# A change to a kernel

A Trainium2 kernel in raw Bass. Each change is traced through the code before it is run; then its result is given, and at the end why.

## The inputs

From the reference program:

~~~python
kernel_name = 'mk_perceiver_d1_seqx_r4_670a15'
~~~

The reference program's inputs, by name, type and shape:

~~~text
x: float32 [4, 256, 256]
ctx_1024: float32 [4, 4096, 256]
L0_xattn_w1_w: float32 [256, 256]
L0_xattn_w1_b: float32 [256]
L0_xattn_w2_w: float32 [256, 512]
L0_xattn_w2_b: float32 [256]
L0_attn_q_w: float32 [256, 256]
L0_attn_q_b: float32 [256]
L0_attn_k_w: float32 [256, 256]
L0_attn_k_b: float32 [256]
L0_attn_v_w: float32 [256, 256]
L0_attn_v_b: float32 [256]
L0_attn_o_w: float32 [256, 256]
L0_attn_o_b: float32 [256]
L0_ffn_gate_w: float32 [8, 256]
L0_ffn_wg: float32 [8, 1024, 256]
L0_ffn_wu: float32 [8, 1024, 256]
L0_ffn_wd: float32 [8, 256, 1024]
~~~

## The kernel

This version passes the check below. Parts that the changes do not touch are left out, as marked.

~~~python
import concourse.bass as bass
from concourse import mybir
from contextlib import ExitStack
F32 = mybir.dt.float32
I32 = mybir.dt.int32
ALU = mybir.AluOpType
ACT = mybir.ActivationFunctionType
X_AXIS = mybir.AxisListType.X
P = 128
BATCH, NTOK, D = 4, 256, 256
KEYS = 4096
TOK = BATCH * NTOK
TILES = TOK // P
TPB = NTOK // P
DC = D // P
KT = KEYS // P
BANK = 512
TPG = BANK // P
# ... lines 19 to 27 stand in the diff
NMAT = 3
MATGROUPS = MAT // BANK
SLOT_TILES = (TOK * TOPK + E * (P - 1)) // P
SLOTS = SLOT_TILES * P
EPS = 1e-5
LOWEST = -3.0e38
MASKED = -1.0e30
FIRST = 1
EPB = E // BATCH
def perceiver(nc, x, ctx, w1_w, w1_b, w2_w, w2_b, q_w, q_b, k_w, k_b, v_w, v_b, o_w, o_b,
              gate_w, wg, wu, wd, out):
    stack = ExitStack()
    with stack:
        def sb(name, cols, dt=F32):
            return stack.enter_context(nc.sbuf_tensor(name, [P, cols], dt))
        def sem(name):
            return stack.enter_context(nc.semaphore(name))
        wt_dram = nc.dram_tensor("turned_weights", [E, P, NMAT * MAT], F32).ap()
        xg_dram = nc.dram_tensor("rows_by_expert", [SLOTS, D], F32).ap()
        yg_dram = nc.dram_tensor("results_by_expert", [SLOTS, D], F32).ap()
        region_a = sb("region_a", 2 * KT * D)
        region_s = sb("region_s", TPB * KEYS)
        region_w = sb("region_w", 4 * MAT)
        def cut(region, widths):
            at, parts = 0, []
            for w in widths:
                parts.append(region[:, at:at + w])
                at += w
            assert at <= region.shape[1], (at, region.shape)
            return parts
        ctx_sb = [region_a[:, n * KT * D:(n + 1) * KT * D].rearrange("p (t d) -> p t d", t=KT) for n in range(2)]
        scores = [region_s[:, n * KEYS:(n + 1) * KEYS] for n in range(TPB)]
        w_nat0, w_nat1, w_turn0, w_turn1 = cut(region_w, [MAT] * 4)
        w_nat, w_turn = [w_nat0, w_nat1], [w_turn0, w_turn1]
        xn_f, xnT_f, w1_nat, w2_nat, q_nat, k_nat, v_nat, o_nat = cut(
# ... lines 63 to 83 stand in the diff
        x3n = x3n_f.rearrange("p (t d) -> p t d", t=TILES)
        x3nT = x3nT_f.rearrange("p (c n) -> p c n", c=DC)
        silu, hid = [silu0, silu1], [hid0, hid1]
        xg0, xg1, xgT0, xgT1, hidT0, hidT1, yt0, yt1 = cut(
            region_w, [D] * 2 + [DC * P] * 2 + [INNER] * 2 + [D] * 2)
        xg, xgT, hidT, yt = [xg0, xg1], [xgT0, xgT1], [hidT0, hidT1], [yt0, yt1]
        y_f = region_a[:, 0:2 * TILES * D]
# ... lines 91 to 93 left out
        bfT_t = sb("bfT", DC * TOK)
        bfT = bfT_t[:, :].rearrange("p (c n) -> p c n", c=DC)
        bf_st = [sb(f"bf_batch{n}", DC * NTOK)[:, :].rearrange("p (c n) -> p c n", c=DC) for n in range(2)]
        ctxT_t = sb("ctxT", 2 * DC * BANK)
        ctxT = ctxT_t[:, :].rearrange("p (r c n) -> p r c n", r=2, c=DC)
        pT_t = sb("probsT", 4 * BANK)
# ... lines 100 to 118 stand in the diff
        eps_c = sb("eps", 1)
        bn = sb("ln_stats", TILES * 6)[:, :].rearrange("p (t s) -> p t s", t=TILES)
# ... lines 121 to 125 left out
        lpart = sb("piece_sums", TPB * PIECES)[:, :].rearrange("p (t c) -> p t c", t=TPB)
        lsum = sb("sums", TPB)
# ... lines 128 to 136 stand in the diff
        lower_i = sb("lower_i", E * E)[:, :].rearrange("p (e f) -> p e f", e=E)
        place = sb("place", TILES * E)[:, :].rearrange("p (t e) -> p t e", t=TILES)
# ... lines 139 to 148 left out
        before = sb("counts_before", TILES * E)[:, :].rearrange("p (t e) -> p t e", t=TILES)
# ... lines 150 to 158 left out
        psum = stack.enter_context(nc.psum_tensor("psum", [P, 8 * BANK], F32))
        bank = [psum[:, n * BANK:(n + 1) * BANK] for n in range(8)]
        consts = sem("consts")
        pool_step = sem("pool_step")
        x_loaded, small_loaded = sem("x_loaded"), sem("small_loaded")
        zero_stored = sem("zero_stored")
        ctx_loaded = [[sem(f"ctx_loaded{n}_{q}") for q in range(4)] for n in range(2)]
        w_loaded = [sem(f"w_loaded{n}") for n in range(2)]
        w_stored = [sem(f"w_stored{n}") for n in range(2)]
        dve_step = sem("dve_step")
        var_ready, sd_ready, xn_ready = sem("var_ready"), sem("sd_ready"), sem("xn_ready")
        setup_done, setup_act, setup_dve = sem("setup_done"), sem("setup_act"), sem("setup_dve")
# ... lines 171 to 173 left out
        scores_done, scores_out = sem("scores_done"), sem("scores_out")
        max_ready, exp_done = sem("max_ready"), sem("exp_done")
        probs_turned, probsT_ready, pv_done = sem("probs_turned"), sem("probsT_ready"), sem("pv_done")
        w_turned, w_out = sem("w_turned"), sem("w_out")
# ... lines 178 to 190 stand in the diff
        slots_ready = sem("slots_ready")
        scattered = sem("scattered")
# ... lines 193 to 198 left out
        hid_turned, hidT_ready = sem("hid_turned"), sem("hidT_ready")
        y_done, y_ready = sem("y_done"), sem("y_ready")
# ... lines 201 to 208 stand in the diff
                 (k_nat.rearrange("p (c n) -> p c n", c=DC), k_w.rearrange("(c p) n -> p c n", p=P)),
                 (v_nat.rearrange("p (c n) -> p c n", c=DC), v_w.rearrange("(c p) n -> p c n", p=P)),
                 (o_nat.rearrange("p (c n) -> p c n", c=DC), o_w.rearrange("(c p) n -> p c n", p=P)),
                 (b1c[:, :], w1_b.rearrange("(c p) -> p c", p=P)),
                 (b2r[:, :], w2_b.rearrange("(a n) -> a n", a=1).broadcast_to([P, D])),
                 (vbr[:, :], v_b.rearrange("(a n) -> a n", a=1).broadcast_to([P, D])),
                 (obr[:, :], o_b.rearrange("(a n) -> a n", a=1).broadcast_to([P, D])),
# ... lines 216 to 231 stand in the diff
            def load_ctx(b, i, n):
                src = ctx[bass.ds(b, 1)].rearrange("a (p t) d -> p (a t) d", p=P)
                for q in range(4):
                    t = slice(q * KT // 4, (q + 1) * KT // 4)
                    sp.dma_start(ctx_sb[n][:, t, :], src[:, t, :]).then_inc(ctx_loaded[n][q], 16)
            def load_piece(b, k):
                e = b * EPB + k // NMAT
                m = k % NMAT
                if k >= 2:
                    sp.wait_ge(w_turned, b * (EPB * NMAT * MATGROUPS) + (k - 1) * MATGROUPS + FIRST)
                else:
                    sp.wait_ge(w_turned, b * (EPB * NMAT * MATGROUPS) + FIRST)
                if m < 2:
                    src = (wg, wu)[m][bass.ds(e, 1)].rearrange("a (c p) n -> p (a c) n", p=P)
                    dst = w_nat[k % 2].rearrange("p (c n) -> p c n", c=IC)
                else:
                    src = wd[bass.ds(e, 1)].rearrange("a (c p) n -> p (a c) n", p=P)
                    dst = w_nat[k % 2].rearrange("p (c n) -> p c n", c=DC)
# ... lines 250 to 279 left out
            def load_tile(j, n, waits):
# ... lines 281 to 284 left out
                rows = wt_dram[bass.ds(e, 1), :, :].rearrange("a p n -> p (a n)")
# ... lines 286 to 297 left out
            for t in range(TILES):
                sp.wait_ge(out_ready, t + 1)
                sp.dma_start(out.rearrange("b (t p) d -> p (b t) d", p=P)[:, t, :], x3n[:, t, :]).then_inc(out_stored, 16)
            sp.wait_ge(out_stored, 16 * TILES)
        @block.gpsimd
        def _(pool):
# ... lines 304 to 319 stand in the diff
                                    pattern=[[1, P]], channel_multiplier=-1).then_inc(consts, 1)
            nc.gpsimd.affine_select(out=lower_i, in_=lower_i, compare_op=ALU.is_gt, fill=0.0, base=0,
                                    pattern=[[1, E], [-1, E]], channel_multiplier=0).then_inc(consts, 1)
            nc.gpsimd.iota(steps[:, :], pattern=[[P, E]], base=0, channel_multiplier=0,
# ... lines 324 to 337 stand in the diff
            pool.wait_ge(setup_act, 11)
            with pool.Fori(0, BATCH // 2) as i:
                pool.wait_ge(scores_done, i * (2 * TPB * CHUNKS) + FIRST)
# ... lines 341 to 357 stand in the diff
                for n in range(TOPK):
                    pool.indirect_dma_start(
                        out=xg_dram, out_offset=bass.IndirectOffsetOnAxis(ap=slot[n][:, t:t + 1], axis=0),
                        in_=x3n[:, t, :], in_offset=None).then_inc(scattered, 16)
            pool.wait_ge(y_stored[0], 16 * ((SLOT_TILES + 1) // 2) + FIRST)
            pool.wait_ge(y_stored[1], 16 * (SLOT_TILES // 2) + FIRST)
            for t in range(TILES):
                for n in range(TOPK):
                    pool.indirect_dma_start(
                        out=y_of[:, n, t, :], out_offset=None,
                        in_=yg_dram, in_offset=bass.IndirectOffsetOnAxis(ap=slot[n][:, t:t + 1], axis=0)).then_inc(gathered[t], 16)
        @block.scalar
        def _(act):
# ... lines 371 to 373 left out
            def copy(dst, src):
                return nc.scalar.activation(dst, src, ACT.Copy)
# ... lines 376 to 379 left out
            for s in range(4):
                act.wait_ge(setup_done, s + 1)
                copy(xnT[:, s // 2, (s % 2) * BANK:(s % 2 + 1) * BANK], bank[s]).then_inc(setup_act, 1)
            act.wait_ge(setup_done, 5)
            copy(w1T, bank[4].rearrange("p (c n) -> p c n", c=DC)).then_inc(setup_act, 1)
            for s in range(2):
                act.wait_ge(setup_done, 6 + s)
                copy(w2T[:, 2 * s:2 * s + 2, :], bank[5 + s].rearrange("p (c n) -> p c n", c=2)).then_inc(setup_act, 1)
            act.wait_ge(b1_scaled, 1)
            for s in range(4):
                act.wait_ge(setup_done, 8 + s)
# ... lines 391 to 406 stand in the diff
                        act.wait_ge(ctx_turned, b * (CHUNKS * DC) + (ch * DC + c + 1))
                        if c == 0:
                            act.wait_ge(scores_done, b * (CHUNKS * TPB) + max(ch - 1, 0) * TPB + FIRST)
                        copy(ctxT[:, ch % 2, c, :], bank[c]).then_inc(ctxT_ready, 1)
                for t in range(TPB):
                    act.wait_ge(max_ready, b * TPB + t + 1)
                    if t == 0:
                        act.wait_ge(o_ready, b * TPB + FIRST)
                    for k in range(PIECES):
                        part = scores[t][:, k * (KEYS // PIECES):(k + 1) * (KEYS // PIECES)]
# ... lines 417 to 463 stand in the diff
                copy(x3nT[:, s // 2, (s % 2) * BANK:(s % 2 + 1) * BANK], bank[s]).then_inc(p3_act, 1)
            act.wait_ge(lm_ready, 1)
            nc.scalar.activation(ex, ex, ACT.Exp).then_inc(gate_exp, 1)
            def tile_silu(j, n):
                for half in range(2):
                    act.wait_ge(g_done, j * 2 + half + 1)
                    if half == 0 and j is not 0:
                        act.wait_ge(hid_ready, j)
                    nc.scalar.activation(silu[n][:, half * BANK:(half + 1) * BANK], bank[half], ACT.Silu).then_inc(silu_ready, 1)
            def tile_hidT(j, n):
                for half in range(2):
                    act.wait_ge(hid_turned, j * 2 + half + 1)
# ... lines 476 to 488 left out
        def _(dve):
            step = [0]
            def then(ins):
                step[0] += 1
                ins.then_inc(dve_step, 1)
                dve.wait_ge(dve_step, step[0])
# ... lines 495 to 518 left out
            with dve.Fori(0, BATCH) as b:
# ... lines 520 to 525 left out
                for ch in range(CHUNKS):
                    for t in range(TPB):
                        dve.wait_ge(scores_done, b * (CHUNKS * TPB) + (ch * TPB + t + 1) + FIRST)
                        nc.vector.tensor_scalar(scores[t][:, ch * BANK:(ch + 1) * BANK], bank[2 + t], 1.0, LOWEST, ALU.mult, ALU.max,
                                                accum_out=cmax[:, t, ch:ch + 1]).then_inc(scores_out, 1)
# ... lines 531 to 556 left out
                for t in range(TPB):
                    dve.wait_ge(o_turned, b * TPB + t + 1)
                    nc.vector.tensor_copy(oT[:, t], bank[7][:, t * D:(t + 1) * D].rearrange("p (c n) -> p c n", c=DC)).then_inc(oT_ready, 1)
                dve.wait_ge(fused_done, b + 1)
                part = xr[:, bass.ds(b * TPB, TPB), :]
                nc.vector.tensor_tensor(part, part, bank[6].rearrange("p (t d) -> p t d", t=TPB), ALU.add).then_inc(x1_ready, 1)
                assert mine[0] == PER
            step[0] += BATCH * PER
# ... lines 565 to 631 stand in the diff
            then(nc.vector.tensor_copy(lo, bank[4][:, 0:TILES * E].rearrange("p (t e) -> p t e", t=TILES)))
            for t in range(TILES):
                other = lo[:, t, :].rearrange("p (a f) -> p a f", a=1).broadcast_to([P, E, E])
                own = lo[:, t, :].rearrange("p (e a) -> p e a", a=1).broadcast_to([P, E, E])
                nc.vector.tensor_tensor(above[:, t], other, own, ALU.is_gt)
                last = nc.vector.tensor_tensor(ties[:, t], other, own, ALU.is_equal)
            then(last)
            flat = "p t e f -> p t (e f)"
# ... lines 640 to 723 left out
        def _(pe):
            def turn(dst, src):
                return nc.tensor.transpose(dst, src, ident[0:src.shape[0], 0:src.shape[0]])
            def turn_tiles(src, s):
                c, half = s // 2, s % 2
                for k in range(TPG):
                    last = turn(bank[s][:, k * P:(k + 1) * P], src[:, half * TPG + k, c * P:(c + 1) * P])
                return last
# ... lines 732 to 767 left out
            with pe.Fori(0, BATCH // 2) as i:
                for n in range(2):
# ... lines 770 to 843 left out
                    for t in range(TPB):
                        pe.wait_ge(oT_ready, b * TPB + t + 1 + FIRST)
# ... lines 846 to 849 left out
            pe.wait_ge(x1_ready, BATCH + FIRST)
            pe.wait_ge(w_out, BATCH * WGR + FIRST)
            for s in range(4):
                if s < 2:
# ... lines 854 to 936 stand in the diff
                if s < 2:
                    pe.wait_ge(xn_ready, 2 * TILES + TPG * (s + 1))
                turn_tiles(x3n, s).then_inc(p3_done, 1)
# ... lines 940 to 946 left out
            rows = chosen.rearrange("p t e -> p (t e)")
# ... lines 948 to 957 left out
            def tile_up(j, n, arrived):
                pe.wait_ge(up_loaded[n], arrived)
                pe.wait_ge(xgT_ready, j + 1)
                for m, done in enumerate((g_done, u_done)):
                    for half in range(2):
# ... lines 963 to 967 left out
                        for c in range(DC):
                            at = m * MAT + c * INNER + half * BANK
# ... lines 970 to 972 left out
            def tile_down(j, n, arrived):
# ... lines 974 to 977 left out
                for half in range(2):
                    for k in range(TPG):
                        at = (half * TPG + k) * P
# ... lines 981 to 1023 left out
~~~

## The check

Each version is built for the chip and then run in the instruction-level simulator with its race detector on. The run must end, and the outputs must be finite and agree with the reference within bounds. A version can fail by a data race, a semaphore race, a deadlock, NaN or inf, wrong values, a read of memory that it has not written, or a refusal by the build. The simulator fills memory that was never written with NaN and refuses most reads of bytes that still belong to an earlier tile. The race detector takes semaphore waits and drains, with what follows from them, as order. Queue order serves between TensorE's matmuls and transposes, except in the row-tile case below; on another engine it does not order a compute instruction's write after an earlier compute instruction's read, whatever the distance. It also counts as data races, when nothing orders them, two engines on one PSUM bank and 32-partition quadrant, reads included; two matmuls from different row tiles of one tiling mode into one bank and quadrant; and two Pool instructions in which different Q7 cores both read or both write the same 16 partitions, the cores being counted from each operand's start partition. A wait on an engine's compute instruction covers its earlier compute instructions. Most reads of SBUF or PSUM bytes last written under another tensor's name are refused, padding included.

## Change 1, to the kernel above

~~~diff
--- before.py
+++ after.py
@@ -19,9 +19,12 @@
 CHUNKS = KEYS // BANK
 PIECES = 4
 HEADS, DH, WIN = 16, 16, 64
-SPAN = P + WIN
-HC = 4
-PADTOK = WIN + NTOK
+HPC = P // DH
+SEEN = [P, P + WIN]
+KEY0 = [0, P - WIN]
+UNITS = [(t, hc) for t in range(2) for hc in range(DC)]
+GROUPS = [HPC * (t + 1) // 4 for t, _ in UNITS]
+GROUP0 = [sum(GROUPS[:u]) for u in range(len(UNITS))]
 E, INNER, TOPK = 8, 1024, 2
 IC = INNER // P
 MAT = D * INNER // P
@@ -63,21 +66,15 @@
             region_s, [TILES * D, DC * TOK, DC * D, DC * 2 * D, DC * D, DC * D, DC * D, DC * D])
         xn = xn_f.rearrange("p (t d) -> p t d", t=TILES)
         xnT = xnT_f.rearrange("p (c n) -> p c n", c=DC)
-        qT_f, kT_f, va_f, vb_f, x2nT_f = cut(
-            region_a, [HC * TOK, HC * BATCH * PADTOK, TILES * D, TILES * D, DC * BATCH * PADTOK])
-        qT = qT_f.rearrange("p (c n) -> p c n", c=HC)
-        kT = kT_f.rearrange("p (c b n) -> p c b n", c=HC, b=BATCH)
-        v_first = va_f.rearrange("p (t d) -> p t d", t=TILES)
-        v_last = vb_f.rearrange("p (t d) -> p t d", t=TILES)
-        x2nT = x2nT_f.rearrange("p (c b n) -> p c b n", c=DC, b=BATCH)
-        x2n_f, sl0, sl1, heads_f = cut(region_s, [TILES * D, HEADS // 2 * SPAN, HEADS // 2 * SPAN, TILES * D])
-        x2n = x2n_f.rearrange("p (t d) -> p t d", t=TILES)
-        local = [s.rearrange("p (j c k) -> p j c k", j=4, c=2) for s in (sl0, sl1)]
-        heads = heads_f.rearrange("p (t d) -> p t d", t=TILES)
-        headsT_f, q_st0, q_st1, k_st0, k_st1 = cut(region_w, [DC * TOK, HC * P, HC * P, HC * SPAN, HC * SPAN])
+        qT_f, kT_f, v_f, x2nT_f, sl0, sl1, sl2, sl3 = cut(region_a, [DC * TOK] * 4 + [HPC * P] * 2 + [HPC * NTOK] * 2)
+        qT, kT, x2nT = [r.rearrange("p (c n) -> p c n", c=DC) for r in (qT_f, kT_f, x2nT_f)]
+        v_tok = v_f.rearrange("p (t d) -> p t d", t=TILES)
+        local = [s.rearrange("p (h k) -> p h k", h=HPC) for s in (sl0, sl1, sl2, sl3)]
+        x2n = cut(region_s, [TILES * D])[0].rearrange("p (t d) -> p t d", t=TILES)
+        headsT_f, q_own0, q_own1, v_own_f = cut(region_w, [DC * TOK, HPC * P, HPC * P, TPB * DC * HPC * P])
         headsT = headsT_f.rearrange("p (c n) -> p c n", c=DC)
-        q_st = [s.rearrange("p (c n) -> p c n", c=HC) for s in (q_st0, q_st1)]
-        k_st = [s.rearrange("p (c n) -> p c n", c=HC) for s in (k_st0, k_st1)]
+        q_own = [s.rearrange("p (h n) -> p h n", h=HPC) for s in (q_own0, q_own1)]
+        v_own = v_own_f.rearrange("p (t c h n) -> p t c h n", t=TPB, c=DC, h=HPC)
         w_up = [region_a[:, n * 2 * MAT:(n + 1) * 2 * MAT] for n in range(2)]
         w_down = [region_a[:, (4 + n) * MAT:(5 + n) * MAT] for n in range(2)]
         x3n_f, x3nT_f, silu0, silu1, hid0, hid1 = cut(region_s, [TILES * D, DC * TOK] + [INNER] * 4)
@@ -100,19 +97,20 @@
         pT = pT_t[:, :].rearrange("p (r k n) -> p r k n", r=4, k=TPG)
         w1T = sb("w1T", DC * D)[:, :].rearrange("p (c n) -> p c n", c=DC)
         w2T = sb("w2T", 2 * DC * D)[:, :].rearrange("p (c n) -> p c n", c=2 * DC)
-        qwT = sb("qwT", DC * HC * P)[:, :].rearrange("p (c n) -> p c n", c=DC)
-        kwT = sb("kwT", DC * HC * P)[:, :].rearrange("p (c n) -> p c n", c=DC)
+        qwT = sb("qwT", DC * D)[:, :].rearrange("p (c n) -> p c n", c=DC)
+        kwT = sb("kwT", DC * D)[:, :].rearrange("p (c n) -> p c n", c=DC)
         vwT = sb("vwT", DC * D)[:, :].rearrange("p (c n) -> p c n", c=DC)
         owT = sb("owT", DC * D)[:, :].rearrange("p (c n) -> p c n", c=DC)
         gwT = sb("gwT", DC * E)[:, :].rearrange("p (c e) -> p c e", c=DC)
         ident = sb("ident", P)
         zeros = sb("zeros", D)
-        mask = sb("mask", TPB * SPAN)[:, :].rearrange("p (t k) -> p t k", t=TPB)
+        mask = [sb(f"mask{t}", SEEN[t]) for t in range(TPB)]
+        head_rows = sb("head_rows", HPC)
         earlier = sb("earlier", P)
         ones = sb("ones", P)
         b1c = sb("b1_cols", DC)
-        qbc = sb("qb_cols", HC)
-        kbc = sb("kb_cols", HC)
+        qbc = sb("qb_cols", DC)
+        kbc = sb("kb_cols", DC)
         b2r = sb("b2_rows", D)
         vbr = sb("vb_rows", D)
         obr = sb("ob_rows", D)
@@ -128,9 +126,9 @@
         linv = sb("inv_sums", TPB)
         o_sb = sb("cross_out", TPB * D)[:, :].rearrange("p (t d) -> p t d", t=TPB)
         oT = sb("cross_outT", TPB * D)[:, :].rearrange("p (t c n) -> p t c n", t=TPB, c=DC)
-        hmax = sb("head_max", 2 * 8)[:, :].rearrange("p (s j c) -> p s j c", s=2, j=4)
-        hsum = sb("head_sum", 2 * HEADS)[:, :].rearrange("p (t h) -> p t h", t=TPB)
-        hinv = sb("head_inv", 2 * HEADS)[:, :].rearrange("p (t h) -> p t h", t=TPB)
+        hmax, hbias, hsum, hinv = [sb(name, len(UNITS) * HPC)[:, :].rearrange("p (u h) -> p u h", u=len(UNITS))
+                                   for name in ("head_max", "head_bias", "head_sum", "head_inv")]
+        pause = sb("pause", 1)
         lo = sb("logits", TILES * E)[:, :].rearrange("p (t e) -> p t e", t=TILES)
         above = sb("above", TILES * E * E)[:, :].rearrange("p (t e f) -> p t e f", t=TILES, e=E)
         ties = sb("ties", TILES * E * E)[:, :].rearrange("p (t e f) -> p t e f", t=TILES, e=E)
@@ -178,13 +176,13 @@
         o_ready, o_turned, oT_ready = sem("o_ready"), sem("o_turned"), sem("oT_ready")
         fused_done, x1_ready = sem("fused_done"), sem("x1_ready")
         p2_done, p2_act, p2_dve = sem("p2_done"), sem("p2_act"), sem("p2_dve")
-        staged = sem("staged")
-        local_done, local_out = sem("local_done"), sem("local_out")
-        centred, local_exp = sem("centred"), sem("local_exp")
-        first_turned, last_turned = sem("first_turned"), sem("last_turned")
-        first_ready, last_ready = sem("first_ready"), sem("last_ready")
-        localpv_done, heads_ready = sem("localpv_done"), sem("heads_ready")
-        p2c_done, p2c_act, x2_ready = sem("p2c_done"), sem("p2c_act"), sem("x2_ready")
+        zeroed = sem("zeroed")
+        q_ready, v_ready = sem("q_ready"), sem("v_ready")
+        local_done, row_max, bias_ready, local_exp = sem("local_done"), sem("row_max"), sem("bias_ready"), sem("local_exp")
+        inv_ready, normed = sem("inv_ready"), sem("normed")
+        local_turned, localT_ready, localpv_done = sem("local_turned"), sem("localT_ready"), sem("localpv_done")
+        heads_ready = sem("heads_ready")
+        p2c_done = sem("p2c_done")
         p3_done, p3_act, logits_out = sem("p3_done"), sem("p3_act"), sem("logits_out")
         lm_ready, gate_exp = sem("lm_ready"), sem("gate_exp_done")
         chosen_ready, ranks_done = sem("chosen_ready"), sem("ranks_done")
@@ -201,8 +199,8 @@
         y_stored = [sem(f"y_stored{n}") for n in range(2)]
         gathered = [sem(f"gathered{n}") for n in range(TILES)]
         out_ready, out_stored = sem("out_ready"), sem("out_stored")
-        rooms = [w_turned, pv_done, scores_done, local_done, o_ready, localpv_done, probs_turned, *w_stored, last_turned,
-                 probsT_ready, scores_out, w_out, x1_ready, oT_ready, local_out, first_ready, last_ready, heads_ready, *y_stored]
+        rooms = [w_turned, pv_done, scores_done, local_done, o_ready, localpv_done, probs_turned, *w_stored, local_turned,
+                 probsT_ready, scores_out, w_out, x1_ready, oT_ready, row_max, localT_ready, heads_ready, *y_stored]
         small = [(w1_nat.rearrange("p (c n) -> p c n", c=DC), w1_w.rearrange("(c p) n -> p c n", p=P)),
                  (w2_nat.rearrange("p (c n) -> p c n", c=DC), w2_w.rearrange("(c p) n -> p c n", p=P)),
                  (q_nat.rearrange("p (c n) -> p c n", c=DC), q_w.rearrange("(c p) n -> p c n", p=P)),
@@ -216,16 +214,13 @@
                  ]
         for c in range(DC):
             small.append((gwT[:, c, :], gate_w[:, c * P:(c + 1) * P].rearrange("e p -> p e")))
-        for j in range(4):
-            small += [(cols[32 * j:32 * j + DH, :], b.rearrange("(c j i) -> j i c", j=4, i=DH)[j])
-                      for cols, b in ((qbc, q_b), (kbc, k_b))]
+        small += [(cols[:, :], b.rearrange("(c p) -> p c", p=P)) for cols, b in ((qbc, q_b), (kbc, k_b))]
         N_SMALL = len(small)
-        N_CONST = 14
+        N_CONST = 11
         block = stack.enter_context(nc.Block())
         @block.sync
         def _(sp):
             sp.dma_start(xr, x.rearrange("b (t p) d -> p (b t) d", p=P)).then_inc(x_loaded, 16)
-            sp.wait_ge(consts, N_CONST)
             for dst, src in small:
                 with nc.allow_non_contiguous_dma(reason="a few small columns, once"):
                     sp.dma_start(dst, src).then_inc(small_loaded, 16)
@@ -304,16 +299,14 @@
             for room in rooms:
                 pool.sem_inc(room, FIRST)
             nc.gpsimd.memset(zeros[:, :], 0.0).then_inc(consts, 1)
-            nc.gpsimd.memset(qbc[:, :], 0.0).then_inc(consts, 1)
-            nc.gpsimd.memset(kbc[:, :], 0.0).then_inc(consts, 1)
-            nc.gpsimd.memset(qwT, 0.0).then_inc(consts, 1)
-            nc.gpsimd.memset(kwT, 0.0).then_inc(consts, 1)
             nc.gpsimd.memset(eps_c[:, :], EPS).then_inc(consts, 1)
             nc.gpsimd.memset(ones[:, :], 1.0).then_inc(consts, 1)
             nc.gpsimd.memset(ident[:, :], 0.0).then_inc(pool_step, 1)
-            nc.gpsimd.memset(mask, 0.0).then_inc(pool_step, 1)
+            nc.gpsimd.memset(mask[0][:, :], 0.0).then_inc(pool_step, 1)
+            nc.gpsimd.memset(mask[1][:, :], 0.0).then_inc(pool_step, 1)
+            nc.gpsimd.memset(head_rows[:, :], 1.0).then_inc(pool_step, 1)
             nc.gpsimd.memset(lower_i, 1.0).then_inc(pool_step, 1)
-            pool.wait_ge(pool_step, 3)
+            pool.wait_ge(pool_step, 5)
             nc.gpsimd.affine_select(out=ident[:, :], in_=ident[:, :], compare_op=ALU.not_equal, fill=1.0, base=0,
                                     pattern=[[-1, P]], channel_multiplier=1).then_inc(consts, 1)
             nc.gpsimd.affine_select(out=earlier[:, :], in_=ones[:, :], compare_op=ALU.is_gt, fill=0.0, base=0,
@@ -324,14 +317,17 @@
                            allow_small_or_imprecise_dtypes=True).then_inc(consts, 1)
             nc.gpsimd.iota(tileno[:, :], pattern=[[1, SLOT_TILES]], base=0, channel_multiplier=0,
                            allow_small_or_imprecise_dtypes=True).then_inc(consts, 1)
-            nc.gpsimd.affine_select(out=mask, in_=mask, compare_op=ALU.is_ge, fill=MASKED, base=0,
-                                    pattern=[[0, TPB], [1, SPAN]], channel_multiplier=-1).then_inc(pool_step, 1)
-            pool.wait_ge(pool_step, 4)
-            nc.gpsimd.affine_select(out=mask, in_=mask, compare_op=ALU.is_ge, fill=MASKED, base=WIN,
-                                    pattern=[[0, TPB], [-1, SPAN]], channel_multiplier=1).then_inc(pool_step, 1)
-            pool.wait_ge(pool_step, 5)
-            nc.gpsimd.affine_select(out=mask[:, 0, :], in_=mask[:, 0, :], compare_op=ALU.is_ge, fill=MASKED, base=-WIN,
-                                    pattern=[[1, SPAN]], channel_multiplier=0).then_inc(consts, 2)
+            for t in range(TPB):
+                nc.gpsimd.affine_select(out=mask[t][:, :], in_=mask[t][:, :], compare_op=ALU.is_ge, fill=MASKED, base=t * P - KEY0[t],
+                                        pattern=[[-1, SEEN[t]]], channel_multiplier=1).then_inc(pool_step, 1)
+            nc.gpsimd.affine_select(out=head_rows[:, :], in_=head_rows[:, :], compare_op=ALU.is_ge, fill=0.0, base=0,
+                                    pattern=[[-DH, HPC]], channel_multiplier=1).then_inc(pool_step, 1)
+            pool.wait_ge(pool_step, 8)
+            for t in range(TPB):
+                nc.gpsimd.affine_select(out=mask[t][:, :], in_=mask[t][:, :], compare_op=ALU.is_ge, fill=MASKED, base=WIN - t * P + KEY0[t],
+                                        pattern=[[1, SEEN[t]]], channel_multiplier=-1).then_inc(consts, 1)
+            nc.gpsimd.affine_select(out=head_rows[:, :], in_=head_rows[:, :], compare_op=ALU.is_ge, fill=0.0, base=DH - 1,
+                                    pattern=[[DH, HPC]], channel_multiplier=-1).then_inc(consts, 1)
             pool.wait_ge(consts, N_CONST)
             pool.dma_start(xg_dram.rearrange("(t p) d -> p t d", p=P),
                            zeros[:, :].rearrange("p (a d) -> p a d", a=1).broadcast_to([P, SLOT_TILES, D])).then_inc(zero_stored, 16)
@@ -341,17 +337,19 @@
                 for n in range(2):
                     nc.gpsimd.tensor_copy(bf_st[n], bfT[:, :, bass.ds(i * (2 * NTOK) + n * NTOK, NTOK)]).then_inc(bf_ready, 1)
             pool.wait_ge(pv_done, BATCH * TPB * CHUNKS + FIRST)
-            nc.gpsimd.memset(x2nT[:, :, :, 0:WIN], 0.0).then_inc(staged, 1)
-            nc.gpsimd.memset(kT[:, :, :, 0:WIN], 0.0).then_inc(staged, 1)
-            pool.wait_ge(p2_act, 4 + 4 * HC)
-            pool.wait_ge(w_stored[0], 16 * E * NMAT // 2 + FIRST)
-            pool.wait_ge(w_stored[1], 16 * E * NMAT // 2 + FIRST)
-            pool.wait_ge(staged, 2)
+            pool.wait_ge(w_turned, BATCH * EPB * NMAT * MATGROUPS + FIRST)
+            for n in range(2):
+                pool.wait_ge(w_stored[n], 16 * E * NMAT // 2 + FIRST)
+            nc.gpsimd.memset(v_own_f, 0.0).then_inc(zeroed, 1)
+            for hc in range(DC):
+                nc.gpsimd.memset(local[DC + hc][:, :, 0:KEY0[1]], 0.0).then_inc(zeroed, 1)
+            pool.wait_ge(p2_act, 4 + 2 * DC)
             with pool.Fori(0, BATCH) as b:
-                pool.wait_ge(local_done, b * (2 * TPB) + FIRST)
-                for t in range(TPB):
-                    nc.gpsimd.tensor_copy(q_st[t], qT[:, :, bass.ds(b * NTOK + t * P, P)]).then_inc(staged, 1)
-                    nc.gpsimd.tensor_copy(k_st[t], kT[:, :, bass.ds(b, 1), t * P:t * P + SPAN].rearrange("p c a n -> p c (a n)")).then_inc(staged, 1)
+                for u, (t, hc) in enumerate(UNITS):
+                    pool.wait_ge(local_done, b * len(UNITS) + max(u - 1, 0) + FIRST)
+                    src = qT[:, hc, bass.ds(b * NTOK + t * P, P)].rearrange("p (a n) -> p a n", a=1).broadcast_to([P, HPC, P])
+                    own = head_rows[:, :].rearrange("p (h a) -> p h a", a=1).broadcast_to([P, HPC, P])
+                    nc.gpsimd.tensor_tensor(q_own[u % 2], src, own, ALU.mult).then_inc(q_ready, 1)
             pool.wait_ge(slots_ready, 1)
             pool.wait_ge(zero_stored, 16)
             for t in range(TILES):
@@ -391,16 +389,9 @@
                 kc, half = s // 2, s % 2
                 nc.scalar.activation(bfT[:, kc, half * BANK:(half + 1) * BANK], bank[(7 + s) % 8], ACT.Identity,
                                      bias=b1c[:, kc:kc + 1], scale=float(D) ** -0.5).then_inc(setup_act, 1)
-            for s, (dst, padded) in enumerate(((qwT, True), (kwT, True), (vwT, False), (owT, False))):
+            for s, dst in enumerate((qwT, kwT, vwT, owT)):
                 act.wait_ge(setup_done, 16 + s)
-                src = bank[(15 + s) % 8]
-                if padded:
-                    for c in range(DC):
-                        last = copy(dst[:, c, :].rearrange("p (h s) -> p h s", s=32)[:, :, 0:DH],
-                                    src[:, c * D:(c + 1) * D].rearrange("p (h i) -> p h i", i=DH))
-                else:
-                    last = copy(dst, src.rearrange("p (c n) -> p c n", c=DC))
-                last.then_inc(setup_act, 1)
+                copy(dst, bank[(15 + s) % 8].rearrange("p (c n) -> p c n", c=DC)).then_inc(setup_act, 1)
             with act.Fori(0, BATCH) as b:
                 for ch in range(CHUNKS):
                     for c in range(DC):
@@ -417,47 +408,45 @@
                         nc.scalar.activation(part, part, ACT.Exp, bias=nmax[:, t:t + 1],
                                              accum_out=lpart[:, t, k:k + 1]).then_inc(exp_done, 1)
             sqrt_of_var(2)
-            act.wait_ge(staged, 2)
             for s in range(4):
                 act.wait_ge(p2_done, s + 1)
-                c, half = s // 2, s % 2
-                copy(x2nT[:, c, 2 * half:2 * half + 2, WIN:PADTOK],
-                     bank[s].rearrange("p (b n) -> p b n", b=2)).then_inc(p2_act, 1)
-            for s in range(4, 4 + 2 * HC):
+                copy(x2nT[:, s // 2, (s % 2) * BANK:(s % 2 + 1) * BANK], bank[s]).then_inc(p2_act, 1)
+            for s in range(4, 4 + 4 * DC):
                 act.wait_ge(p2_done, s + 1)
-                c, half = (s - 4) // 2, s % 2
-                nc.scalar.activation(qT[:, c, half * BANK:(half + 1) * BANK], bank[s % 8], ACT.Identity,
-                                     bias=qbc[:, c:c + 1]).then_inc(p2_act, 1)
-            for s in range(4 + 2 * HC, 4 + 4 * HC):
-                act.wait_ge(p2_done, s + 1)
-                c, half = (s - 4 - 2 * HC) // 2, s % 2
-                nc.scalar.activation(kT[:, c, 2 * half:2 * half + 2, WIN:PADTOK],
-                                     bank[s % 8].rearrange("p (b n) -> p b n", b=2), ACT.Identity,
-                                     bias=kbc[:, c:c + 1]).then_inc(p2_act, 1)
-            with act.Fori(0, BATCH) as b:
-                def local_softmax(n):
-                    act.wait_ge(centred, b * 4 + n + 1)
-                    flat = (sl0, sl1)[n % 2]
-                    nc.scalar.activation(flat, flat, ACT.Exp, scale=float(DH) ** -0.5).then_inc(local_exp, 1)
-                def local_turn(n):
-                    for g in range(2):
-                        act.wait_ge(first_turned, b * 8 + n * 2 + g + 1)
-                        if g == 0:
-                            act.wait_ge(localpv_done, b * 4 + n + FIRST)
-                        copy(pT[:, g], bank[4 + g].rearrange("p (k n) -> p k n", k=4)).then_inc(first_ready, 1)
-                        act.wait_ge(last_turned, b * 8 + n * 2 + g + 1 + FIRST)
-                        copy(pT[0:WIN, 2 + g], bank[6][0:WIN].rearrange("p (k n) -> p k n", k=4)).then_inc(last_ready, 1)
-                local_softmax(0)
-                local_softmax(1)
-                local_turn(0)
-                local_softmax(2)
-                local_turn(1)
-                local_softmax(3)
-                local_turn(2)
-                local_turn(3)
-            for s in range(4):
-                act.wait_ge(p2c_done, s + 1)
-                copy(headsT[:, s // 2, (s % 2) * BANK:(s % 2 + 1) * BANK], bank[s]).then_inc(p2c_act, 1)
+                dst, bias = ((qT, qbc), (kT, kbc))[(s - 4) // (2 * DC)]
+                c, half = (s - 4) // 2 % DC, s % 2
+                nc.scalar.activation(dst[:, c, half * BANK:(half + 1) * BANK], bank[s % 8], ACT.Identity,
+                                     bias=bias[:, c:c + 1]).then_inc(p2_act, 1)
+            def local_softmax(b, u):
+                t = UNITS[u][0]
+                act.wait_ge(bias_ready, b * len(UNITS) + u + 1)
+                for h in range(HPC):
+                    part = local[u][:, h, KEY0[t]:KEY0[t] + SEEN[t]]
+                    last = nc.scalar.activation(part, part, ACT.Exp, bias=hbias[:, u, h:h + 1], scale=float(DH) ** -0.5,
+                                                accum_out=hsum[:, u, h:h + 1])
+                last.then_inc(local_exp, 1)
+            def local_evict(b, u):
+                for g in range(GROUP0[u], GROUP0[u] + GROUPS[u]):
+                    act.wait_ge(local_turned, b * sum(GROUPS) + g + 1 + FIRST)
+                    if g == GROUP0[u]:
+                        act.wait_ge(localpv_done, b * len(UNITS) + u + FIRST)
+                    copy(pT[:, g % 4], bank[4 + g % 2].rearrange("p (k n) -> p k n", k=TPG)).then_inc(localT_ready, 1)
+            def local_batch(b, more):
+                local_evict(b, 0)
+                local_softmax(b, 2)
+                local_evict(b, 1)
+                local_softmax(b, 3)
+                local_evict(b, 2)
+                if more:
+                    local_softmax(b + 1, 0)
+                local_evict(b, 3)
+                if more:
+                    local_softmax(b + 1, 1)
+            local_softmax(0, 0)
+            local_softmax(0, 1)
+            with act.Fori(0, BATCH - 1) as b:
+                local_batch(b, True)
+            local_batch(BATCH - 1, False)
             sqrt_of_var(3)
             for s in range(4):
                 act.wait_ge(p3_done, s + 1)
@@ -565,67 +554,76 @@
             dve.wait_ge(x1_ready, BATCH + FIRST)
             dve.wait_ge(probs_turned, BATCH * TPB * CHUNKS + FIRST)
             layer_norm(x2n, 2)
-            for b in range(BATCH):
-                for part, rows in enumerate((P, WIN)):
-                    s = 4 + 4 * HC + 2 * b + part
-                    dve.wait_ge(p2_done, s + 1)
-                    nc.vector.tensor_tensor((v_first, v_last)[part][0:rows, 2 * b:2 * b + 2, :],
-                                            bank[s % 8][0:rows].rearrange("p (t d) -> p t d", t=2),
-                                            vbr[0:rows, :].rearrange("p (a d) -> p a d", a=1).broadcast_to([rows, 2, D]),
-                                            ALU.add).then_inc(p2_dve, 1)
-            step_at2 = step[0]
-            PER2 = 2 * 4 + 4
-            with dve.Fori(0, BATCH) as b:
-                mine2 = [0]
-                def then_l(ins):
-                    mine2[0] += 1
-                    ins.then_inc(dve_step, 1)
-                    dve.wait_ge(dve_step, b * PER2 + (step_at2 + mine2[0]))
-                def centre(n):
-                    t = n // 2
-                    dve.wait_ge(local_done, b * 4 + n + 1 + FIRST)
-                    dve.wait_ge(last_turned, b * 8 + max(n - 1, 0) * 2 + FIRST)
-                    s = local[n % 2]
-                    psl = psum[:, 0:4 * BANK].rearrange("p (j c k) -> p j c k", j=4, c=2)[:, :, :, 0:SPAN]
-                    for c in range(2):
-                        last = nc.vector.tensor_tensor(s[:, :, c, :], psl[:, :, c, :],
-                                                       mask[:, t:t + 1, :].broadcast_to([P, 4, SPAN]), ALU.add)
-                    last.then_inc(local_out, 1)
-                    dve.wait_ge(local_out, b * 4 + n + 1 + FIRST)
-                    m = hmax[:, n % 2]
-                    then_l(nc.vector.tensor_reduce(m, s, axis=X_AXIS, op=ALU.max))
-                    f = (sl0, sl1)[n % 2].rearrange("p (h k) -> p h k", k=SPAN)
-                    mf = m.rearrange("p j c -> p (j c)").rearrange("p (h a) -> p h a", a=1)
-                    nc.vector.tensor_tensor(f, f, mf.broadcast_to([P, 8, SPAN]), ALU.subtract).then_inc(centred, 1)
-                def sums(n):
-                    t, h = n // 2, n % 2
-                    dve.wait_ge(local_exp, b * 4 + n + 1)
-                    dst = hsum[:, t, 8 * h:8 * h + 8].rearrange("p (c j) -> p j c", c=2)
-                    then_l(nc.vector.tensor_reduce(dst, local[n % 2], axis=X_AXIS, op=ALU.add))
-                def out_heads(t):
-                    then_l(nc.vector.reciprocal(hinv[:, t, :], hsum[:, t, :]))
-                    dve.wait_ge(localpv_done, b * 4 + 2 * t + 2 + FIRST)
-                    inv = hinv[:, t, :].rearrange("p (h a) -> p h a", a=1).broadcast_to([P, HEADS, DH])
-                    nc.vector.tensor_tensor(heads[:, bass.ds(b * TPB + t, 1), :].rearrange("p a (h i) -> p (a h) i", h=HEADS),
-                                            bank[7][:, 0:D].rearrange("p (h i) -> p h i", h=HEADS), inv, ALU.mult).then_inc(heads_ready, 1)
-                centre(0)
-                centre(1)
-                sums(0)
-                centre(2)
-                sums(1)
-                out_heads(0)
-                centre(3)
-                sums(2)
-                sums(3)
-                then_l(nc.vector.memset(hmax[:, 0], 0.0))
-                then_l(nc.vector.memset(hmax[:, 1], 0.0))
-                out_heads(1)
-                assert mine2[0] == PER2, mine2
-            step[0] += BATCH * PER2
-            for s in range(4):
-                dve.wait_ge(p2c_done, 4 + s + 1)
+            for s in range(4):
+                dve.wait_ge(p2_done, 4 + 4 * DC + s + 1)
+                nc.vector.tensor_tensor(v_tok[:, 2 * s:2 * s + 2, :], bank[(4 + 4 * DC + s) % 8].rearrange("p (t d) -> p t d", t=2),
+                                        vbr[:, :].rearrange("p (a d) -> p a d", a=1).broadcast_to([P, 2, D]),
+                                        ALU.add).then_inc(p2_dve, 1)
+            dve.wait_ge(p2_dve, 4)
+            dve.wait_ge(zeroed, 1 + DC)
+            def local_values(b):
+                dve.wait_ge(localpv_done, b * len(UNITS) + FIRST)
+                for t in range(TPB):
+                    for hc in range(DC):
+                        dst = v_own_f[:, (t * DC + hc) * HPC * P:(t * DC + hc + 1) * HPC * P]
+                        dst = dst.rearrange("p (h n) -> p h n", h=HPC)
+                        for h in range(HPC):
+                            cols = slice(h * DH, (h + 1) * DH)
+                            last = nc.vector.tensor_copy(dst[:, h, cols], v_tok[:, bass.ds(b * TPB + t, 1), hc * P + h * DH:hc * P + (h + 1) * DH].rearrange("p a n -> p (a n)"))
+                last.then_inc(v_ready, 1)
+            def local_max(b, u):
+                t = UNITS[u][0]
+                dve.wait_ge(local_done, b * len(UNITS) + u + 1 + FIRST)
+                dve.wait_ge(local_turned, b * sum(GROUPS) + FIRST)
+                wide = P if t == 0 else NTOK
+                nc.vector.memset(pause[:, 0:1], 0.0)
+                for h in range(HPC):
+                    at = (u * HPC * P if t == 0 else 0) + h * wide
+                    last = nc.vector.tensor_tensor_reduce(
+                        out=local[u][:, h, KEY0[t]:KEY0[t] + SEEN[t]], in0=psum[:, at:at + SEEN[t]], in1=mask[t][:, :],
+                        scale=1.0, scalar=LOWEST, op0=ALU.add, op1=ALU.max, accum_out=hmax[:, u, h:h + 1])
+                last.then_inc(row_max, 1)
+                dve.wait_ge(row_max, b * len(UNITS) + u + 1 + FIRST)
+                nc.vector.tensor_scalar(hbias[:, u, :], hmax[:, u, :], -float(DH) ** -0.5, None, ALU.mult).then_inc(bias_ready, 1)
+            def local_norm(b, u):
+                t = UNITS[u][0]
+                dve.wait_ge(local_exp, b * len(UNITS) + u + 1)
+                nc.vector.reciprocal(hinv[:, u, :], hsum[:, u, :]).then_inc(inv_ready, 1)
+                dve.wait_ge(inv_ready, b * len(UNITS) + u + 1)
+                part = local[u][:, :, KEY0[t]:KEY0[t] + SEEN[t]]
+                nc.vector.tensor_tensor(part, part, hinv[:, u, :].rearrange("p (h a) -> p h a", a=1).broadcast_to([P, HPC, SEEN[t]]),
+                                        ALU.mult).then_inc(normed, 1)
+            def local_out(b, u):
+                t, hc = UNITS[u]
+                dve.wait_ge(localpv_done, b * len(UNITS) + u + 1 + FIRST)
+                nc.vector.tensor_copy(headsT[:, hc, bass.ds(b * NTOK + t * P, P)], bank[6 + u % 2][:, 0:P]).then_inc(heads_ready, 1)
+            def local_batch(b, more):
+                local_norm(b, 0)
+                local_max(b, 2)
+                local_norm(b, 1)
+                local_out(b, 0)
+                local_max(b, 3)
+                local_norm(b, 2)
+                local_out(b, 1)
+                if more:
+                    local_max(b + 1, 0)
+                local_norm(b, 3)
+                local_out(b, 2)
+                if more:
+                    local_max(b + 1, 1)
+                local_out(b, 3)
+                if more:
+                    local_values(b + 1)
+            local_values(0)
+            local_max(0, 0)
+            local_max(0, 1)
+            with dve.Fori(0, BATCH - 1) as b:
+                local_batch(b, True)
+            local_batch(BATCH - 1, False)
+            for s in range(4):
+                dve.wait_ge(p2c_done, s + 1)
                 part = xr[:, 2 * s:2 * s + 2, :]
-                then(nc.vector.tensor_tensor(part, part, bank[4 + s].rearrange("p (t d) -> p t d", t=2), ALU.add))
+                then(nc.vector.tensor_tensor(part, part, bank[s].rearrange("p (t d) -> p t d", t=2), ALU.add))
                 then(nc.vector.tensor_tensor(part, part, obr[:, :].rearrange("p (a d) -> p a d", a=1).broadcast_to([P, 2, D]), ALU.add))
             layer_norm(x3n, 3)
             dve.wait_ge(p3_done, 5)
@@ -854,83 +852,81 @@
                     pe.wait_ge(xn_ready, TILES + TPG * (s + 1))
                 turn_tiles(x2n, s).then_inc(p2_done, 1)
             pe.wait_ge(p2_act, 4)
-            pe.wait_ge(staged, 2)
-            for s in range(4, 4 + 4 * HC):
-                w = qwT if s < 4 + 2 * HC else kwT
-                c4, half = (s - 4) // 2 % HC, s % 2
+            for s in range(4, 4 + 4 * DC):
+                w = (qwT, kwT)[(s - 4) // (2 * DC)]
+                hc, half = (s - 4) // 2 % DC, s % 2
                 if s >= 8:
                     pe.wait_ge(p2_act, s - 7)
                 for c in range(DC):
-                    last = nc.tensor.matmul(bank[s % 8].rearrange("p (b n) -> p b n", b=2), w[:, c, c4 * P:(c4 + 1) * P],
-                                            x2nT[:, c, 2 * half:2 * half + 2, WIN:PADTOK], start=c == 0, stop=c == DC - 1)
+                    last = nc.tensor.matmul(bank[s % 8], w[:, c, hc * P:(hc + 1) * P], x2nT[:, c, half * BANK:(half + 1) * BANK],
+                                            start=c == 0, stop=c == DC - 1)
                 last.then_inc(p2_done, 1)
-            for b in range(BATCH):
-                for part, rows in enumerate((P, WIN)):
-                    s = 4 + 4 * HC + 2 * b + part
-                    if s < 8 + 4 + 4 * HC:
-                        pe.wait_ge(p2_act, s - 7)
-                    else:
-                        pe.wait_ge(p2_dve, s - 7 - 4 - 4 * HC)
-                    for t in range(TPB):
-                        at = t * P + part * P
-                        for c in range(DC):
-                            last = nc.tensor.matmul(bank[s % 8][0:rows, t * D:(t + 1) * D], x2nT[:, c, b, at:at + rows], vwT[:, c, :],
-                                                    start=c == 0, stop=c == DC - 1)
-                    last.then_inc(p2_done, 1)
-            pe.wait_ge(p2_act, 4 + 4 * HC)
-            pe.wait_ge(p2_dve, 2 * BATCH)
-            with pe.Fori(0, BATCH) as b:
-                def local_score(n):
-                    t, h = n // 2, n % 2
-                    pe.wait_ge(staged, b * (2 * TPB) + 2 + 2 * (t + 1))
-                    pe.wait_ge(local_out, b * 4 + n + FIRST)
-                    for c in range(2):
-                        for j in range(4):
-                            rows = slice(32 * j, 32 * j + DH)
-                            last = nc.tensor.matmul(bank[j][:, c * D:c * D + SPAN], q_st[t][rows, 2 * h + c, :], k_st[t][rows, 2 * h + c, :],
-                                                    start=True, stop=True)
-                    last.then_inc(local_done, 1)
-                def local_weigh(n):
-                    t, h = n // 2, n % 2
-                    pe.wait_ge(local_exp, b * 4 + n + 1)
-                    for g in range(2):
-                        pe.wait_ge(first_ready, b * 8 + n * 2 + FIRST)
-                        pe.wait_ge(last_ready, b * 8 + n * 2 + g + FIRST)
-                        for j in range(4):
-                            last = turn(bank[4 + g][:, j * P:(j + 1) * P], local[n % 2][:, j, g, 0:P])
-                        last.then_inc(first_turned, 1)
-                        for j in range(4):
-                            last = turn(bank[6][0:WIN, j * P:(j + 1) * P], local[n % 2][:, j, g, P:SPAN])
-                        last.then_inc(last_turned, 1)
-                    if h == 0:
-                        pe.wait_ge(heads_ready, b * TPB + t + FIRST)
-                    for g in range(2):
-                        pe.wait_ge(first_ready, b * 8 + n * 2 + g + 1 + FIRST)
-                        pe.wait_ge(last_ready, b * 8 + n * 2 + g + 1 + FIRST)
-                        for j in range(4):
-                            cols = slice(((2 * h + g) * 4 + j) * DH, ((2 * h + g) * 4 + j + 1) * DH)
-                            tile = bass.ds(b * TPB + t, 1)
-                            nc.tensor.matmul(bank[7][:, cols], pT[:, g, j, :], v_first[:, tile, cols].rearrange("p a n -> p (a n)"),
-                                             start=True, stop=False)
-                            last = nc.tensor.matmul(bank[7][:, cols], pT[0:WIN, 2 + g, j, :], v_last[0:WIN, tile, cols].rearrange("p a n -> p (a n)"),
-                                                    start=False, stop=True)
-                    last.then_inc(localpv_done, 1)
-                local_score(0)
-                local_score(1)
-                local_weigh(0)
-                local_score(2)
-                local_weigh(1)
-                local_score(3)
-                local_weigh(2)
-                local_weigh(3)
-            pe.wait_ge(heads_ready, TILES + FIRST)
-            for s in range(4):
-                turn_tiles(heads, s).then_inc(p2c_done, 1)
-            pe.wait_ge(p2c_act, 4)
-            for s in range(4):
+            for s in range(4):
+                at = 4 + 4 * DC + s
+                pe.wait_ge(p2_act, at - 7)
                 for t in range(2):
                     for c in range(DC):
-                        last = nc.tensor.matmul(bank[4 + s][:, t * D:(t + 1) * D], headsT[:, c, (2 * s + t) * P:(2 * s + t + 1) * P],
+                        last = nc.tensor.matmul(bank[at % 8][:, t * D:(t + 1) * D], x2nT[:, c, (2 * s + t) * P:(2 * s + t + 1) * P],
+                                                vwT[:, c, :], start=c == 0, stop=c == DC - 1)
+                last.then_inc(p2_done, 1)
+            pe.wait_ge(p2_act, 4 + 4 * DC)
+            pe.wait_ge(p2_dve, 4)
+            pe.wait_ge(zeroed, 1 + DC)
+            def local_score(b, u):
+                t, hc = UNITS[u]
+                pe.wait_ge(q_ready, b * len(UNITS) + u + 1)
+                pe.wait_ge(row_max, b * len(UNITS) + u + FIRST)
+                for h in range(HPC):
+                    at = u * HPC * P + h * P if t == 0 else h * NTOK
+                    last = nc.tensor.matmul(psum[:, at:at + SEEN[t]], q_own[u % 2][:, h, :],
+                                            kT[:, hc, bass.ds(b * NTOK + KEY0[t], SEEN[t])], start=True, stop=True)
+                last.then_inc(local_done, 1)
+            def local_weigh(b, u):
+                t, hc = UNITS[u]
+                pe.wait_ge(normed, b * len(UNITS) + u + 1)
+                tiles = t + 1
+                heads = TPG // tiles
+                def local_turn(g):
+                    at = GROUP0[u] + g
+                    pe.wait_ge(localT_ready, b * sum(GROUPS) + max(at - 1, 0) + FIRST)
+                    for k in range(TPG):
+                        h, kt = g * heads + k // tiles, k % tiles
+                        last = turn(bank[4 + at % 2][:, k * P:(k + 1) * P], local[u][:, h, kt * P:(kt + 1) * P])
+                    last.then_inc(local_turned, 1)
+                local_turn(0)
+                if u == 0:
+                    pe.wait_ge(v_ready, b + 1)
+                pe.wait_ge(heads_ready, b * len(UNITS) + max(u - 1, 0) + FIRST)
+                for g in range(GROUPS[u]):
+                    if g + 1 < GROUPS[u]:
+                        local_turn(g + 1)
+                    pe.wait_ge(localT_ready, b * sum(GROUPS) + GROUP0[u] + g + 1 + FIRST)
+                    for k in range(TPG):
+                        h, kt = g * heads + k // tiles, k % tiles
+                        last = nc.tensor.matmul(bank[6 + u % 2][:, 0:P], v_own[:, kt, hc, h, :], pT[:, (GROUP0[u] + g) % 4, k, :],
+                                                start=g == 0 and k == 0, stop=g == GROUPS[u] - 1 and k == TPG - 1)
+                last.then_inc(localpv_done, 1)
+            def local_batch(b, more):
+                local_weigh(b, 0)
+                local_score(b, 2)
+                local_weigh(b, 1)
+                local_score(b, 3)
+                local_weigh(b, 2)
+                if more:
+                    local_score(b + 1, 0)
+                local_weigh(b, 3)
+                if more:
+                    local_score(b + 1, 1)
+            local_score(0, 0)
+            local_score(0, 1)
+            with pe.Fori(0, BATCH - 1) as b:
+                local_batch(b, True)
+            local_batch(BATCH - 1, False)
+            pe.wait_ge(heads_ready, BATCH * len(UNITS) + FIRST)
+            for s in range(4):
+                for t in range(2):
+                    for c in range(DC):
+                        last = nc.tensor.matmul(bank[s][:, t * D:(t + 1) * D], headsT[:, c, (2 * s + t) * P:(2 * s + t + 1) * P],
                                                 owT[:, c, :], start=c == 0, stop=c == DC - 1)
                 last.then_inc(p2c_done, 1)
             for s in range(4):
~~~

### Trace

1. The diff, hunk by hunk.
   - Constants: `SPAN`, `HC`, `PADTOK` go. HPC = 128//16 = 8, SEEN = [128, 192], KEY0 = [0, 64], UNITS = (0,0),(0,1),(1,0),(1,1). GROUPS = 8*(t+1)//4 = [2, 2, 4, 4], sum 12, GROUP0 = [0, 2, 4, 8].
   - Region cuts: region_a holds qT, kT, v_tok, x2nT, four `local` buffers; region_s holds x2n; region_w holds headsT, q_own, v_own.
   - Small tensors: narrower qwT/kwT, two masks, `head_rows`, `pause`, per-unit hmax/hbias/hsum/hinv.
   - Semaphores and `rooms`: new names, with `local_turned`, `row_max`, `localT_ready` given FIRST.
   - SP: q/k bias load whole; N_CONST 11; the consts wait is removed.
   - Pool: masks, head_rows, zeroing of v_own and `local[2..3]`, the q_own loop.
   - Act: setup copies, p2 copies, softmax per head, evictions of banks 4/5 to pT.
   - DVE: v_tok, v_own, max, norm, headsT copies.
   - PE: projections, scores in banks 0-3, turns in 4/5, weighted values in 6/7, output projection in banks 0-3.

2. Do the regions fit? region_a is 2*32*256 = 16384 columns. The cut takes 4*2048 + 2*1024 + 2*2048 = 14336. region_w is 4*2048 = 8192; the cut takes 2048 + 1024 + 1024 + 2*2*8*128 = 8192 exactly. x2n takes 2048 of 8192. Separate tensors shrink by qwT/kwT alone, 2*512 columns, far more than the additions. Space closes.

3. Do the Pool constants count out? Consts: zeros, eps, ones (3), ident, earlier, lower_i (6), two iotas (8), two masks (10), head_rows (11). This equals `N_CONST = 11`. pool_step: five memsets, then two first mask selects and one head_rows select, 8, matching `pool.wait_ge(pool_step, 8)`. head_rows keeps p-16h >= 0 and 15+16h-p >= 0, which is the head's own rows. For t=1 the masks keep 64+p-k >= 0 and k-p >= 0; with query 128+p and key 64+k that is a distance of 0 to 64, the old window. For t=0 they keep p-k >= 0 and 64+k-p >= 0. Values are right.

4. Does the removed SP wait expose anything? It kept bias loads behind the qbc/kbc memsets, which are gone, and the loads now fill all rows. Whether PE and Act wait on consts themselves is in left-out lines, so no fault can be set down there.

5. Projections: PE s=4..11 uses bank s%8. s=8 waits p2_act 1 and s=11 waits 4, which are the evictions of banks 0..3. V uses at=12..15 in banks 4..7, waiting p2_act 5..8, the Q evictions of those banks. DVE waits p2_done 13..16. Act gives 4+8 = 12, and Pool's wait of 8 covers all of qT. Counts agree.

6. Is the zeroing safe? Pool waits pv_done in full, so the ctx reads are over; w_turned 96+1, so w_nat is read; and w_stored 192+1 each, so w_turn is stored. Both consumers wait `zeroed` 3 = 1 + DC. Closed.

7. q_own reuse: unit u waits local_done >= 4b + max(u-1,0) + 1, so score u-2 has finished with the slot. At b=1, u=0 it waits 5, meaning four scores of batch 0, whose q_ready 4 came before. No cycle here. Score banks: units 0 and 1 take banks 0-1 and 2-3; units 2 and 3 take 0-3 at h*256. `pe.wait_ge(row_max, b * len(UNITS) + u + FIRST)` holds each score behind the previous maxima. DVE reads the same offsets.

8. Start of the local phase for b=0. DVE runs `local_values(0)`, `local_max(0, 0)`, `local_max(0, 1)`. The second wait of each max is `dve.wait_ge(local_turned, b * sum(GROUPS) + FIRST)` = 1, met by Pool's `sem_inc`. PE does scores 0 and 1, then `local_weigh(0, 0)` after normed 1. Act exponentiates units 0 and 1. Nothing blocks.

9. First trip of the loop, b=0, more=True. DVE order: norm 0, max(0,2), norm 1, out 0, max(0,3), norm 2, out 1, then `local_max(b + 1, 0)`, and only afterwards `local_norm(b, 3)`.
   What does `local_max(1, 0)` need? local_done 4+0+1+1 = 6, and local_turned 1*12 + 1 = 13.
   PE order: weigh 0, score 2, weigh 1, score 3, weigh 2, score(1,0), weigh 3. Score(1,0) waits q_ready 5 and row_max 4+0+1 = 5. Row_max after max(0,3) is 4+1 = 5, so the score runs and local_done reaches 6. The first wait is met.

10. Can local_turned reach 13 there? It increases once per `local_turn`, GROUPS[u] times per unit. Pool gives 1, unit 0 gives 2, unit 1 gives 2, unit 2 gives 4: total 9. The remaining four come from `local_weigh(0, 3)`, which begins with `pe.wait_ge(normed, b * len(UNITS) + u + 1)` = 4. normed is incremented only by `local_norm`, and units 0, 1, 2 have given 3. The fourth is `local_norm(0, 3)`, queued on DVE behind the blocked `local_max(1, 0)`.
   So DVE waits for 13 with 9 present, and PE waits for normed 4 with 3 present.

11. Could anything else free it? Act's eviction waits on the same counter as g+1+FIRST: for unit 2's last group, g=7, that is 9, confirming the scale of one increment per group. Act then does `local_softmax(1, 0)`, waiting bias_ready 5, which also follows the blocked max. Pool only gives FIRST once and its loop gives q_ready. No other line increments local_turned or normed. The wait sits in every unit's max; units 2 and 3 of batch b ask only for 12b+1, which is met by then, so only the batch-ahead max(b+1,0) and max(b+1,1) look at a whole finished batch. The first of them never returns.

12. Earlier candidates for b=0. Turn banks alternate 4/5, and `max(at - 1, 0)` holds turn at behind the eviction of at-2. Act writes pT[g%4] after localpv_done u, so earlier matmuls have read it. Banks 6/7 wait heads_ready u-1, which covers unit u-2. hbias is read by Act after bias_ready. tensor_tensor_reduce has one PSUM tensor input and one SBUF, which the Trainium skill's PSUM page permits (at most one from PSUM). v_own is filled before weigh 0 through v_ready 1. No earlier fault is found in the printed lines.

13. Forecast: a certain cycle on every schedule, in the first local loop trip: DVE `local_max(1, 0)` needs unit 3's turns, PE needs normed from `local_norm(0, 3)`, and that stands after it on DVE. The run should stop without ending; no printed line gives a race or refusal before that.

Verdict before the run: it deadlocks (chance of passing: 3 in 100).

### Result

The version deadlocked.

~~~text
DeadlockException: Deadlock detected!
simulate(): machine quiescent with 30 timeline(s) still parked — deadlock:
  core 0 I-1540: parked on SemWait { wait: SyncWait { sync_type: semaphore, id: 154, ant_name: Some("local_turned"), wait_mode: sem_ge_reg, wait_value: None, wait_reg: Some("DVE_tmp_1537") }, receive_overhead_ns: 7 }
  core 0 I-191: parked on SemWait { wait: SyncWait { sync_type: semaphore, id: 166, ant_name: Some("slots_ready"), wait_mode: sem_ge_imm, wait_value: Some(1), wait_reg: None }, receive_overhead_ns: 0 }
  core 0 I-3634: parked on SemWait { wait: SyncWait { sync_type: semaphore, id: 153, ant_name: Some("normed"), wait_mode: sem_ge_reg, wait_value: None, wait_reg: Some("PE_tmp_3543") }, receive_overhead_ns: 12 }
  core 0 I-4179: parked on SemWait { wait: SyncWait { sync_type: semaphore, id: 148, ant_name: Some("local_done"), wait_mode: sem_ge_reg, wait_value: None, wait_reg: Some("Pool_tmp_479") }, receive_overhead_ns: 8 }
[cut]
~~~

## Trying a fix

Steps 9 to 11 found it: I-1540 is DVE's `local_turned` wait, I-3634 PE's `normed` wait. Units 0 and 1 run a batch ahead; `local_done` already orders their refill after their own turns, so only units 2 and 3 keep the whole-batch wait.

~~~diff
--- before.py
+++ after.py
@@ -575,5 +575,6 @@
                 t = UNITS[u][0]
                 dve.wait_ge(local_done, b * len(UNITS) + u + 1 + FIRST)
-                dve.wait_ge(local_turned, b * sum(GROUPS) + FIRST)
+                if t == 1:
+                    dve.wait_ge(local_turned, b * sum(GROUPS) + FIRST)
                 wide = P if t == 0 else NTOK
                 nc.vector.memset(pause[:, 0:1], 0.0)
~~~

`local_score(b + 1, 0)` follows `local_weigh(b, 2)` on PE, and `local_score(b + 1, 1)` follows `local_weigh(b, 3)`, so `local_done` covers the old turns of `local[0]` and `local[1]`. DVE then reaches `local_norm(b, 3)`. No count or space changes. The remaining risk is a race or a wrong value that the deadlock hid, or a left-out line; the printed waits appear to close, so passing is likely. Chance of passing: 77 in 100.

The patched version passed the check.

The run confirms that the cycle is gone and that the waits, those in the left-out lines included, suffice under the check; the patched version was not run on a chip. The patch cures the fault and gives up no overlap and no part of the change. `if t == 1:` keeps a wait that `local_done` also covers, since `local_score(b, 2)` follows `local_weigh(b, 0)` on PE. Another mend would be to ask only for the unit's own turns.

## Why change 1 failed

A wait may ask only for increments that are posted before it or can still be posted while it blocks its own queue. Before the change each batch ended inside its own trip: `centre(n)` asked `last_turned` for `b * 8 + max(n - 1, 0) * 2 + FIRST`, turns that needed no later DVE work.

A chip would hang too: the counts are the code's own, and the Trainium skill's page on debugging hangs lists unsatisfiable semaphore waits as a cause.

The trace in hindsight. The forecast was right. Step 10 decided it, with 13 asked against 9 present and `normed` at 3 of 4. One false step, harmless: step 11 says "only the batch-ahead max(b+1,0) and max(b+1,1) look at a whole finished batch". `local_max(1, 2)` and `local_max(1, 3)` also ask for 12 + 1 = 13, the whole of batch 0; they merely come after `local_norm(0, 3)` in the queue. Step 4 left the order of the constants open because those lines are left out; the patched version passes with the same SP wait removed. The trace named no second fault, and none showed.

To carry over. When a software-pipelined loop issues the next batch's step ahead of this batch's last step on one engine, recount each wait of the moved step against what the engines can post without the instructions that stand behind it in that queue.
